# A change to a kernel

A Trainium2 kernel in raw Bass. Each change is traced through the code before it is run; then its result is given, and at the end why.

## The inputs

The reference program's inputs, by name, type and shape:

~~~text
x: float32 [128, 64, 1024]
itok_B_3_7: int32 [128]
itok_B_4_50: int32 [128]
L0_cond_A: float32 [8, 1024, 16]
L0_cond_B: float32 [8, 16, 1024]
L0_attn_bv_q: float32 [4, 256]
L0_attn_bv_k: float32 [4, 256]
L0_attn_bv_v: float32 [4, 256]
L0_cond2_A: float32 [64, 1024, 16]
L0_cond2_B: float32 [64, 16, 1024]
L0_ffn_W_res: float32 [16, 1024]
L0_ffn_W_pre: float32 [4, 1024]
L0_ffn_W_post: float32 [4, 1024]
L0_ffn_H_res_base: float32 [4, 4]
L0_ffn_H_pre_base: float32 [4]
L0_ffn_H_post_base: float32 [4]
L0_ffn_gate: float32 [1]
L0_ffn_W_branch: float32 [256, 256]
~~~

## The kernel

This version passes the check below. Parts that the changes do not touch are left out, as marked.

~~~python
from contextlib import ExitStack
import concourse.bass as bass
from concourse import mybir
ALU = mybir.AluOpType
ACT = mybir.ActivationFunctionType
AX = mybir.AxisListType.X
F32 = mybir.dt.float32
I32 = mybir.dt.int32
U32 = mybir.dt.uint32
P = 128
B, T, D = 128, 64, 1024
H, HD, R = 4, 256, 16
NA1, NA2 = 8, 64
NPAIR = B // 2
NGRP = NPAIR // 4
NBODY = NGRP // 2
NCH = D // P
NLG = 24 + R
TAU = 0.1
EPS = 1.1920929e-07
SCALE = 4.0 * float(HD) ** -0.5
CP = 16
NCHAIN = 2
NBATCH = NPAIR // (CP * NCHAIN)
HALF = 50
PER_BODY = 24
BPB = NBODY // NBATCH
C_ID, C_SEL, C_MQ, C_MR, C_M8, C_M4, C_CAU, C_EYE = 0, 128, 192, 194, 196, 204, 208, 272
NCON = 288
def program(nc, io):
    with ExitStack() as ctx:
        def sb(name, shape, dt=F32):
            return ctx.enter_context(nc.sbuf_tensor(name, shape, dt))
        def sem(name, n=None):
            if n is None:
                return ctx.enter_context(nc.semaphore(name))
            return [ctx.enter_context(nc.semaphore(f"{name}{i}")) for i in range(n)]
        tab_m = nc.dram_tensor("tab_m", [NA1 * R, H * R], F32).ap()
        tab_c = nc.dram_tensor("tab_c", [NA1 * R * NA2, H * R], F32).ap()
        tab_lg = nc.dram_tensor("tab_lg", [NA2 * R, NLG], F32).ap()
        tab_av = nc.dram_tensor("tab_av", [NA1 * R, D], F32).ap()
        tab_t2 = nc.dram_tensor("tab_t2", [NA2, P, HD], F32).ap()
# ... lines 43 to 64 left out
        brow = sb("brow", [P, 2, 2, D])
        bt = sb("bt", [P, 2, 2, NCH, P])
        cbuf = sb("cbuf", [P, 8192])
        a2_tab = cbuf[:, :]
        ut = cbuf[:, 0:4096].rearrange("p (u j c) -> p u j c", u=2, j=4)
        t2 = cbuf[:, 4096:8192].rearrange("p (u k c) -> p u k c", u=2, k=8)
        av = sb("av", [P, 2, D])
        soft = sb("soft", [P, 2, 4, H * T])
        prob = sb("prob", [P, 2, 4, H * T])
        c_stage = soft[:, :, :, :].rearrange("p u j c -> p (u j c)")
        obd = sb("obd", [P, 2, H * P])
        ubuf = sb("ubuf", [P, 2, H * P])
        mbd = sb("mbd", [P, 2, H, P])
        cbd = sb("cbd", [P, 2, H, 4 * R])
        lbd = sb("lbd", [P, 2, 4 * NLG])
        bn1 = sb("bn1", [P, 2, P])
# ... lines 81 to 98 left out
        ps = ctx.enter_context(nc.psum_tensor("ps", [P, 8, 512], F32))
# ... lines 100 to 104 left out
        wbr = ubuf[:, 1, :]
        bvt = sb("bvt", [H, 3, HD])
        bst = sb("bst", [H, 3, HD])
        bal = sb("bal", [H, 4])
        vqc = sb("vqc", [P, 2, 2, H])
        mst = mbd[:, 0, :, :]
        c24 = mbd[0:24, :, :, :].rearrange("p u h c -> p (u h c)")
        ws = av[:, :, :].rearrange("p u (j c) -> p u j c", j=H)
        eps_c = sb("eps_c", [P, 1])
        idx_av = sb("idx_av", [P, 2], U32)
        mout = cbd[:, 0, 0, :]
        lgs = prob[:, 0, :, :].rearrange("p j c -> p (j c)")
        lgo = prob[:, 1, :, :].rearrange("p j c -> p (j c)")
        in_con = sem("in_con"); in_ids = sem("in_ids"); in_a1 = sem("in_a1"); in_b2 = sem("in_b2")
        in_a2 = sem("in_a2"); in_w = sem("in_w"); in_bv = sem("in_bv"); in_h = sem("in_h")
        bind = sem("bind"); bind_t = sem("bind_t"); bind_c = sem("bind_c")
        a1_scaled = sem("a1_scaled"); vrow = sem("vrow"); avt_made = sem("avt_made")
        tm_mm = sem("tm_mm"); tm_mask = sem("tm_mask"); tm_made = sem("tm_made")
        tc_mm = sem("tc_mm"); tc_ev = sem("tc_ev"); tc_out = sem("tc_out")
        tl_mm = sem("tl_mm"); tl_ev = sem("tl_ev"); tl_t = sem("tl_t"); tl_ev2 = sem("tl_ev2")
        tw_mm = sem("tw_mm"); tw_ev = sem("tw_ev")
        tw_out = sem("tw_out", 2)
        tab_out = sem("tab_out"); tg_out = sem("tg_out"); gate_ok = sem("gate_ok")
        gexp = sem("gexp"); link_ok = sem("link_ok"); ix_ok = sem("ix_ok", 2)
        idx_ok = sem("idx_ok"); nx_ok = sem("nx_ok", 2); t2_copy = sem("t2_copy"); zeros_ok = sem("zeros_ok")
        x_in = sem("x_in", 4); b_in = sem("b_in", 2); rows_in = sem("rows_in", 2)
        wt_mm = sem("wt_mm", 2); wt_ok = sem("wt_ok", 2); cp_ok = sem("cp_ok", 2)
        xb_mm = sem("xb_mm", 2); bn_ok = sem("bn_ok", 2);
# ... lines 133 to 146 left out
        f_mm = sem("f_mm", 4); f_ok = sem("f_ok", 4); out_ok = sem("out_ok", 4)
        def bc(ap, axis, shape):
            return ap.unsqueeze(axis).broadcast_to(shape)
        block = ctx.enter_context(nc.Block())
        @block.sync
        def _(sp):
            sp.dma_start(ids[:, :], io["ids2"].unsqueeze(0)).then_inc(in_ids, 16)
            sp.dma_start(bvt[:, :, :], io["bv"].rearrange("k h c -> h k c")).then_inc(in_bv, 16)
            sp.dma_start(con[:, :], io["con"]).then_inc(in_con, 16)
            sp.dma_start(rowno[:, :], io["rowno"]).then_inc(in_con, 16)
            sp.dma_start(id1r[:, :], io["id1r"]).then_inc(in_con, 16)
            sp.dma_start(id2r[:, :], io["id2r"]).then_inc(in_con, 16)
            sp.dma_start(a1c, io["a1c"]).then_inc(in_a1, 16)
            sp.dma_start(a1t, io["a1t"]).then_inc(in_a1, 16)
            sp.dma_start(b2_tab.rearrange("p (i c) -> p i c", i=NA2),
                         io["b2g"].rearrange("i p c -> p i c")).then_inc(in_b2, 16)
            sp.dma_start(wct, io["wct"]).then_inc(in_w, 16)
            sp.dma_start(wbr.rearrange("p (k c) -> p k c", k=2),
                         io["w_branch"].rearrange("(k p) c -> p k c", p=P)).then_inc(in_w, 16)
            sp.dma_start(a2_tab, io["a2c"]).then_inc(in_a2, 16)
            for k, w in enumerate(("h_res", "h_pre", "h_post")):
                n0, n1 = (0, 16, 20, 24)[k:k + 2]
                sp.dma_start(base24[:, n0:n1], bass.AP(io[w].tensor, 0, [[0, P], [1, n1 - n0]])
                             ).then_inc(in_h, 16)
            sp.dma_start(gate[:, 0:1], bass.AP(io["gate"].tensor, 0, [[0, P], [1, 1]])
                         ).then_inc(in_h, 16)
            sp.dma_start(tab_t2[:, 0:H * R, :], io["a2t"]).then_inc(t2_copy, 16)
            sp.wait_ge(avt_made, 2)
            sp.dma_start(tab_av, a1t).then_inc(tab_out, 16)
            sp.wait_ge(tm_made, 1)
            sp.dma_start(tab_m, mout).then_inc(tab_out, 16)
            for k in range(2):
                sp.wait_ge(tc_ev, 8 * (k + 1))
                sp.dma_start(tab_c.rearrange("(p i) c -> p i c", p=P)[:, 32 * k:32 * k + 32, :],
                             c_stage.rearrange("p (i c) -> p i c", c=H * R)).then_inc(tc_out, 16)
                sp.wait_ge(tc_out, 16 * (k + 1))
            sp.wait_ge(tl_ev2, 8)
            sp.dma_start(tab_lg.rearrange("(k p) c -> p k c", p=P)[:, :, 0:24],
                         lgo[:, 0:8 * 24].rearrange("p (k c) -> p k c", c=24)).then_inc(tg_out, 16)
            sp.wait_ge(tl_ev, 3)
            gram = tab_lg.rearrange("(i k s r) c -> k s r i c", k=4, s=2, r=R)
            for k in range(4):
                for s in range(2):
                    p0 = (2 * k + s) * R
                    sp.dma_start(gram[k, s, :, :, 24:NLG],
                                 lgs[p0:p0 + R, 0:256].rearrange("p (i s c) -> p s i c", s=2, c=R)
                                 [:, s]).then_inc(tg_out, 16)
            sp.wait_ge(tc_mm, 16)
            def load_a(body, first=False):
                for u in range(2):
                    if not first:
                        sp.wait_ge(xb_mm[u], 2 * body)
                    for k in range(2):
                        sp.dma_start(xt[:, u, 2 * k:2 * k + 2, :],
                                     io["x"][bass.ds(((body * 2 + u) * 2 + k) * 2, 2)]
                                     .rearrange("n p c -> p n c")).then_inc(x_in[2 * u + k], 16)
            load_a(0, first=True)
# ... lines 204 to 206 left out
            def adapters(u, body):
                return [sp.value_load(ids[0:1, bass.ds((body * 2 + u) * 8 + q, 1)], min_val=0,
                                      max_val=NA2 - 1) for q in range(8)]
            def load_t2(u, i2):
                for q in range(8):
                    sp.dma_start(t2[:, u, q, :],
                                 tab_t2[bass.ds(i2[q], 1)].rearrange("i k c -> (i k) c")
                                 ).then_inc(t2_in[u], 16)
            def load_x(u, body, first=False):
                for k in range(2):
                    if not first:
                        sp.wait_ge(out_ok[2 * u + k], 16 * body)
                    sp.dma_start(xt[:, u, 2 * k:2 * k + 2, :],
                                 io["xrow"][bass.ds(((body * 2 + u) * 2 + k) * 2, 2)]
                                 .rearrange("n p c -> p n c")).then_inc(x_in[2 * u + k], 16)
            def store_c(u, body):
                for k in range(2):
                    for j in (2 * k, 2 * k + 1):
                        sp.wait_ge(f_ok[j], 4 * body + 2 * u + 2)
                    sp.dma_start(io["out"][bass.ds(((body * 2 + u) * 2 + k) * 2, 2)]
                                 .rearrange("n p c -> p n c"),
                                 xt[:, u, 2 * k:2 * k + 2, :]).then_inc(out_ok[2 * u + k], 16)
            for u in range(2):
                sp.wait_ge(xb_mm[u], 2 * NBODY)
                sp.wait_ge(tw_out[u], 16 * 16)
            sp.wait_ge(t2_copy, 16)
            sp.wait_ge(tw_mm, 32)
            for u in range(2):
                load_t2(u, adapters(u, 0))
                load_x(u, 0, first=True)
            with sp.Fori(0, NBODY - 1) as body:
# ... lines 238 to 247 left out
        def _(pe):
            pe.wait_ge(in_con, 64)
            pe.wait_ge(bind, 1)
            for w in range(2):
                for k in range(2):
                    mm = pe.transpose(ps[:, 0, (2 * w + k) * H:(2 * w + k + 1) * H],
                                      bst[:, w, k * P:(k + 1) * P], ident[0:H, 0:H])
            mm.then_inc(bind_t, 1)
            for h in range(H):
                mm = pe.matmul(ps[:, 1 + h // 2, (h % 2) * HD:(h % 2 + 1) * HD],
                               ident[0:H, h:h + 1].broadcast_to([H, P]), bst[:, 1, :],
                               start=True, stop=True)
            mm.then_inc(vrow, 1)
            pe.wait_ge(a1_scaled, 2)
            for h in range(H):
                for k in range(2):
                    c = (2 * h + k) * P
                    mm = pe.matmul(ps[:, 3, h * P:(h + 1) * P], a1qk[:, c:c + P], a1c[:, c:c + P],
                                   start=(k == 0), stop=(k == 1))
            mm.then_inc(tm_mm, 1)
            pe.wait_ge(in_b2, 16)
            b2v = b2_tab.rearrange("p (i k r) -> p i k r", i=NA2, k=NCH)
            n = 0
            for half in range(2):
                for h in range(H):
                    for s in range(2):
                        if n >= 4:
                            pe.wait_ge(tc_ev, n - 3)
                        for k in range(2):
                            c = 2 * h + k
                            mm = pe.matmul(ps[:, 4 + n % 4, 0:HD], a1v[:, c * P:(c + 1) * P],
                                           b2v[:, 32 * half + 16 * s:32 * half + 16 * s + 16, c, :],
                                           start=(k == 0), stop=(k == 1))
                        mm.then_inc(tc_mm, 1)
                        n += 1
            pe.wait_ge(in_w, 32)
# ... lines 284 to 286 left out
            for s in range(2):
                for c in range(NCH):
                    mm = pe.matmul(ps[0:24, s, :], wct[:, c * 24:(c + 1) * 24],
                                   a2_tab[:, c * D + s * 512:c * D + (s + 1) * 512],
                                   start=(c == 0), stop=(c == NCH - 1))
                mm.then_inc(tl_mm, 1)
            for i in range(8):
                for c in range(NCH):
                    for k in range(4):
                        a = a2_tab[:, c * D + (4 * i + k) * 2 * R:c * D + (4 * i + k + 1) * 2 * R]
                        mm = pe.matmul(ps[32 * k:32 * k + 32, 2, i * 2 * R:(i + 1) * 2 * R], a, a,
                                       start=(c == 0), stop=(c == NCH - 1))
            mm.then_inc(tl_mm, 1)
            pe.wait_ge(tl_ev, 2)
            for k in range(8):
                mm = pe.matmul(ps[:, 0, k * 24:(k + 1) * 24],
                               c24[:, k * P:(k + 1) * P], ident[0:24, 0:24],
                               start=True, stop=True)
            mm.then_inc(tl_t, 1)
            pe.wait_ge(tc_ev, 16)
            for g in range(8):
                for j in range(H):
# ... lines 309 to 311 left out
                    for k in range(2):
                        c = 2 * j + k
                        mm = pe.matmul(ps[:, 4 + j, 0:HD],
                                       a2_tab[:, c * D + g * P:c * D + (g + 1) * P],
                                       wbr[:, k * HD:(k + 1) * HD], start=(k == 0), stop=(k == 1))
                    mm.then_inc(tw_mm, 1)
            def turn_b(u, body, first=False):
                pe.wait_ge(b_in[u], 32 * (body + 1))
                for w in range(2):
                    for k in range(2):
                        if not (first and u == 0 and w == 0):
                            pe.wait_ge(wt_ok[k], 4 * body + 2 * u + w)
                        for c in range(4):
                            mm = pe.transpose(ps[:, k, c * P:(c + 1) * P],
                                              brow[:, u, w, (4 * k + c) * P:(4 * k + c + 1) * P],
                                              ident)
                        mm.then_inc(wt_mm[k], 1)
            def xb(u, w, body, first=False):
                if w == 0:
# ... lines 331 to 336 left out
                for c in range(NCH):
                    for j in range(4):
                        mm = pe.matmul(ps[32 * j:32 * j + 32, 2 + u, w * P:(w + 1) * P],
                                       bt[:, u, w, c, 32 * j:32 * j + 32],
                                       xt[:, u, j, c * P:(c + 1) * P],
                                       start=(c == 0), stop=(c == NCH - 1))
                mm.then_inc(xb_mm[u], 1)
            def turn(u, body):
                pe.wait_ge(bn_ok[u], 2 * body + 2)
                pe.transpose(ps[:, 2 + u, 256:384], btc[:, u, 0:P], ident)
            def query(u, body):
                pe.wait_ge(cp_ok[u], body + 1)
                pe.wait_ge(bd_ok[u], 3 * body + 1)
                for h in range(H):
                    mm = pe.matmul(ps[:, 2 + u, h * T:(h + 1) * T], mbd[:, u, h, :],
                                   btc[:, u, P:P + T], start=True, stop=True)
                mm.then_inc(q_mm[u], 1)
            def score(u, body, first=False):
                pe.wait_ge(q_ok[u], body + 1)
                if not (first and u == 0):
                    pe.wait_ge(s_min[1 - u], 2 * body + 2 * u)
                for j in range(4):
                    pe.matmul(ps[:, 4 + j, 0:H * T], btc[32 * j:32 * j + 32, u, 0:P],
                              qt[32 * j:32 * j + 32, u, :], start=True,
                              stop=True).then_inc(s_mm[u], 1)
            def attend(u, body):
                pe.wait_ge(p_ok[u], 2 * body + 2)
                pe.wait_ge(bt_ok[u], body + 1)
                for j in range(4):
                    pe.matmul(ps[32 * j:32 * j + 32, 2 + u, 0:H * T],
                              bn1[:, u, 32 * j:32 * j + 32], prob[:, u, j, :], start=True,
                              stop=True).then_inc(o_mm[u], 1)
            def cross(u, body):
                pe.wait_ge(obd_ok[u], body + 1)
                pe.wait_ge(oc_ok[u], body + 1)
                pe.wait_ge(bd_ok[u], 3 * body + 2)
                for h in range(H):
                    pe.matmul(ps[:, 2 + u, 256:320], obd[:, u, h * P:(h + 1) * P],
                              cbd[:, u, h, :], start=(h == 0), stop=False)
                pe.matmul(ps[:, 2 + u, 256:320], xb2[:, u, :], select, start=False,
                          stop=True).then_inc(c_mm[u], 1)
            def turn2(u, body):
                pe.wait_ge(b2_ok[u], body + 1)
                pe.wait_ge(u2_ok[u], body + 1)
                pe.transpose(ps[:, 2 + u, 320:448], bn2[:, u, :], ident).then_inc(b2t_mm[u], 1)
            def logit(u, body):
                pe.wait_ge(b2t_ok[u], body + 1)
                pe.wait_ge(bd_ok[u], 3 * body + 3)
                pe.matmul(ps[:, 2 + u, 0:4 * NLG], b2t[:, u, :], lbd[:, u, :], start=True,
                          stop=True).then_inc(lg_mm[u], 1)
            def slot(f, b, first=False):
                if f:
                    turn_b(*f, first)
                    xb(f[0], 0, f[1], first)
                if b:
                    attend(*b)
                if f:
                    xb(f[0], 1, f[1])
                if b:
                    cross(*b)
                if f:
                    turn(*f)
                    query(*f)
                if b:
                    turn2(*b)
                if f:
                    score(*f, first)
                if b:
                    logit(*b)
            def body_a(body, first=False, last=False):
                slot((1, body), (0, body), first)
                slot(None if last else (0, body + 1), (1, body))
# ... lines 409 to 416 left out
            def turn_u(u, k, body, first=False):
                for j in (2 * k, 2 * k + 1):
                    n = 4 * u + j
                    pe.wait_ge(u_ok[j % 2], 4 * body + n // 2 + 1)
                    if not (first and n < 2):
                        pe.wait_ge(ut_ok[j % 2], 4 * body + n // 2)
                    for h in range(H):
                        mm = pe.transpose(ps[:, j % 2, h * P:(h + 1) * P],
                                          ubuf[:, j % 2, h * P:(h + 1) * P], ident)
                    mm.then_inc(ut_mm[j % 2], 1)
            def final(u, half, body, first=False):
                if half == 0:
                    pe.wait_ge(t2_in[u], 128 * (body + 1))
                    pe.wait_ge(av_in[u], 16 * (body + 1))
                    pe.wait_ge(ob_ok[u], body + 1)
                for j in range(4):
                    if half == 0 and j < 2:
                        pe.wait_ge(ut_ok[0], 4 * body + 2 * u + j + 1)
                        pe.wait_ge(ut_ok[1], 4 * body + 2 * u + j + 1)
                    if not (first and u == 0 and half == 0):
                        pe.wait_ge(f_ok[j], 4 * body + 2 * u + half)
                    for h in range(2):
                        n = 2 * half + h
                        for q in range(2):
                            pe.matmul(ps[64 * q:64 * q + 64, 4 + j, h * HD:(h + 1) * HD],
                                      ut[:, u, j, n * P + 64 * q:n * P + 64 * q + 64],
                                      t2[:, u, 2 * j + q, :], start=(h == 0), stop=False,
                                      skip_group_check=True)
                for h in range(2):
                    n = 2 * half + h
                    for j in range(4):
                        rows = slice(32 * j, 32 * j + 32)
                        mm = pe.matmul(ps[:, 4 + j, h * HD:(h + 1) * HD],
                                       obd[rows, u, n * P:(n + 1) * P],
                                       av[rows, u, n * HD:(n + 1) * HD], start=False,
                                       stop=True, skip_group_check=True)
                        if h == 1:
                            mm.then_inc(f_mm[j], 1)
            def body_c(body, first=False, last=False):
                final(0, 0, body, first)
                turn_u(1, 0, body)
                final(0, 1, body)
                turn_u(1, 1, body)
                final(1, 0, body)
                if not last:
                    turn_u(0, 0, body + 1)
                final(1, 1, body)
                if not last:
                    turn_u(0, 1, body + 1)
            for u in range(2):
# ... lines 467 to 476 left out
        @block.scalar
        def _(act):
            act.preload_act_table_set("natural_log_exp_and_others")
            for n in range(16):
                act.wait_ge(tc_mm, n + 1)
                half, h, s = n // 8, (n // 2) % 4, n % 2
                if n == 8:
                    act.wait_ge(tc_out, 16)
                dst = c_stage.rearrange("p (i h r) -> p i h r", h=H, r=R)[:, 16 * s:16 * s + 16, h, :]
                act.activation(dst, ps[:, 4 + n % 4, 0:HD].rearrange("p (i r) -> p i r", r=R),
                               ACT.Copy).then_inc(tc_ev, 1)
            act.wait_ge(in_h, 64)
            act.activation(gate[:, 1:2], gate[:, 0:1], ACT.Abs).then_inc(gexp, 1)
            act.wait_ge(gexp, 1)
            act.activation(gate[:, 2:3], gate[:, 1:2], ACT.Exp, scale=-1.0).then_inc(gexp, 1)
            for s in range(2):
                act.wait_ge(tl_mm, s + 1)
                act.activation(c24[:, s * 512:(s + 1) * 512], ps[0:24, s, :], ACT.Copy
                               ).then_inc(tl_ev, 1)
            act.wait_ge(tl_mm, 3)
            act.activation(lgs[:, 0:256], ps[:, 2, 0:256], ACT.Copy).then_inc(tl_ev, 1)
            act.wait_ge(tl_t, 1)
            for k in range(8):
                act.activation(lgo[:, k * 24:(k + 1) * 24], ps[:, 0, k * 24:(k + 1) * 24],
                               ACT.Copy).then_inc(tl_ev2, 1)
            aw = tab_t2.rearrange("i (w j r) c -> w i j r c", w=2, j=H)[1]
            for g in range(8):
                if g >= 2:
                    act.wait_ge(tw_out[g % 2], 16 * 4 * (g // 2))
                for j in range(H):
                    act.wait_ge(tw_mm, 4 * g + j + 1)
                    act.activation(ws[:, g % 2, j, :], ps[:, 4 + j, 0:HD], ACT.Copy
                                   ).then_inc(tw_ev, 1)
                for j in range(H):
                    act.wait_ge(tw_ev, 4 * g + j + 1)
                    act.dma_start(aw[8 * g:8 * g + 8, j], ws[:, g % 2, j, :]
                                  ).then_inc(tw_out[g % 2], 16)
            def copy_b(u, w, body, first=False):
                act.wait_ge(wt_mm[0], 4 * body + 2 * u + w + 1)
                if not first:
                    act.wait_ge(xb_mm[u], 2 * body)
                act.activation(bt[:, u, w, 0:4, :], ps[:, 0, :].rearrange(
                    "p (k c) -> p k c", k=4), ACT.Copy).then_inc(wt_ok[0], 1)
            def turned(u, body, first=False):
                act.wait_ge(q_mm[u], body + 1)
                if not first:
                    act.wait_ge(o_mm[u], 4 * body)
                act.activation(bn1[:, u, :], ps[:, 2 + u, 256:384], ACT.Copy).then_inc(bt_ok[u], 1)
            def query(u, body):
                act.wait_ge(q_mm[u], body + 1)
                act.activation(qt[:, u, :], ps[:, 2 + u, 0:256], ACT.Copy).then_inc(q_ok[u], 1)
            def sigmoid(u, k, body):
                act.wait_ge(s_mm[u], 4 * body + 2 * k + 2)
                w = soft[:, u, 2 * k:2 * k + 2, :]
                e = 2 * body + k + 1
                act.activation(w, ps[:, 4 + 2 * k:6 + 2 * k, 0:H * T], ACT.Abs).then_inc(s_abs[u], 1)
                act.wait_ge(s_abs[u], e)
                act.activation(w, w, ACT.Exp, scale=-1.0).then_inc(s_e[u], 1)
                act.wait_ge(s_e[u], e)
                act.activation(w, w, ACT.Ln, bias=1.0).then_inc(s_ln[u], 1)
            def weight(u, k, body):
                e = 2 * body + k + 1
                act.wait_ge(s_min[u], e)
                w = prob[:, u, 2 * k:2 * k + 2, :]
                act.activation(w, w, ACT.Exp).then_inc(s_exp[u], 1)
            def keep_o(u, body):
                act.wait_ge(o_mm[u], 4 * body + 4)
                act.wait_ge(obd_ok[u], body + 1)
                act.activation(o_all[:, bass.ds(2 * body + u, 1), :],
                               ps[:, 2 + u, 0:H * T].unsqueeze(1), ACT.Copy).then_inc(oc_ok[u], 1)
            def turned2(u, body):
                act.wait_ge(b2t_mm[u], body + 1)
                act.activation(b2t[:, u, :], ps[:, 2 + u, 320:448], ACT.Copy).then_inc(b2t_ok[u], 1)
            def sums(c):
                return st[:, c, :].rearrange("p (t j k) -> p t j k", j=4, k=4)[:, :, :, 3]
            def k_ratio(c, n, batch):
                act.wait_ge(k_dif[c], batch * 99 + n + 1)
                act.activation(rho[:, c, :].rearrange("p (t i j) -> p t i j", i=4, j=4)[:, :, :, 1:4],
                               dif[:, c, 0:3 * CP].rearrange("p (t j) -> p t j", j=3)
                               .unsqueeze(2).broadcast_to([P, CP, 4, 3]), ACT.Exp
                               ).then_inc(k_rho[c], 1)
            def k_steps(m0, m1, nb, batch):
                for m in range(m0, m1):
                    for c in range(NCHAIN):
                        act.wait_ge(k_sum[c], batch * 99 + nb + m + 1)
                        act.activation((lcol if m % 2 == 0 else lrow)[:, c, :]
                                       .rearrange("p (t j) -> p t j", j=4), sums(c), ACT.Ln
                                       ).then_inc(k_ln[c], 1)
                    for c in range(NCHAIN):
                        k_ratio(c, nb + m, batch)
            def k_matrix(c, done):
                z = zz[:, c, :].rearrange("p (t i j) -> p t j i", i=4, j=4)
                act.activation(kc[:, c, :].rearrange("p (t j i) -> p t j i", i=4, j=4), z, ACT.Exp)
                act.activation(kr[:, c, :], zz[:, c, :], ACT.Exp).then_inc(done[c], 1)
# ... lines 571 to 605 left out
            def slot(f, b, first=False, k=lambda m0, m1: None):
                if b:
                    sigmoid(b[0], 0, b[1])
                k(0, 1)
                if f:
                    copy_b(f[0], 0, f[1], first)
                k(1, 2)
                if b:
                    sigmoid(b[0], 1, b[1])
                k(2, 3)
                if f:
                    copy_b(f[0], 1, f[1], first)
                k(3, 4)
                if b:
                    weight(b[0], 0, b[1])
                k(4, 5)
                if b:
                    weight(b[0], 1, b[1])
                k(5, 8)
                if b:
                    keep_o(*b)
                k(8, 10)
                if f:
                    query(*f)
                    turned(*f, first)
                k(10, 11)
                if b:
                    turned2(*b)
                k(11, 12)
            def body_a(body, nb=None, batch=0, first=False, last=False):
                def k(n):
                    if nb is None:
                        return lambda m0, m1: None
                    return lambda m0, m1: k_steps(n + m0, n + m1, nb, batch)
                slot((1, body), (0, body), first, k(0))
                slot(None if last else (0, body + 1), (1, body), False, k(12))
            def turned_u(u, j, body, first=False):
                b, n = j % 2, 4 * u + j
                act.wait_ge(ut_mm[b], 4 * body + n // 2 + 1)
                if not first:
                    act.wait_ge(f_mm[j], 4 * body + 2 * u - 2)
                act.activation(ut[:, u, j, :], ps[:, b, :], ACT.Copy).then_inc(ut_ok[b], 1)
            def body_c(body, nb=None, batch=0, first=False, last=False):
                for n in range(8):
                    if n < 4:
                        turned_u(1, n, body, first)
                    elif not last:
                        turned_u(0, n - 4, body + 1)
                    if nb is not None:
                        k_steps(3 * n, 3 * n + 3, nb, batch)
            slot((0, 0), None, first=True)
            body_a(0, first=True)
            with act.Fori(1, BPB) as i:
                body_a(i)
            k_start(0)
            with act.Fori(0, 2) as i:
                body_a(BPB + i, 1 + i * PER_BODY, 0)
# ... lines 663 to 679 left out
        def _(dve):
# ... lines 681 to 684 left out
            def link(ins):
                n_link[0] += 1
                ins.then_inc(link_ok, 1)
                dve.wait_ge(link_ok, n_link[0])
# ... lines 689 to 724 left out
            dve.tensor_reduce(mout.rearrange("p (h r) -> p h r", h=H),
                              mst.rearrange("p h (i r) -> p h r i", r=R), AX, ALU.add
                              ).then_inc(tm_made, 1)
            idx_m, idx_c, idx_l = (idx[:, :, k] for k in range(3))
            link(dve.scalar_tensor_tensor(out=idx_m, in0=id1r[:, :], scalar=float(R),
# ... lines 730 to 751 left out
            def copy_b(u, w, body, first=False):
                dve.wait_ge(wt_mm[1], 4 * body + 2 * u + w + 1)
                if not first:
                    dve.wait_ge(xb_mm[u], 2 * body)
                dve.tensor_copy(bt[:, u, w, 4:8, :], ps[:, 1, :].rearrange(
                    "p (k c) -> p k c", k=4)).then_inc(wt_ok[1], 1)
            def split(u, body, first=False):
                for w, dst in enumerate((btc, xb2)):
                    dve.wait_ge(xb_mm[u], 2 * body + 2)
                    if not first:
                        dve.wait_ge(c_mm[u], body)
                    dve.tensor_tensor(dst[:, u, 0:P].rearrange("p (q t) -> p q t", q=2),
                                      ps[:, 2 + u, w * P:(w + 1) * P]
                                      .rearrange("p (q t) -> p q t", q=2), mr, ALU.mult
                                      ).then_inc(bn_ok[u], 1)
                dve.wait_ge(bn_ok[u], 2 * body + 1)
                dve.tensor_tensor(btc[:, u, P:P + T], btc[:, u, 0:T], btc[:, u, T:P], ALU.add
                                  ).then_inc(cp_ok[u], 1)
            def minus(u, k, body):
                dve.wait_ge(s_ln[u], 2 * body + k + 1)
                dve.scalar_tensor_tensor(out=prob[:, u, 2 * k:2 * k + 2, :],
                                         in0=ps[:, 4 + 2 * k:6 + 2 * k, 0:H * T], scalar=0.0,
                                         in1=soft[:, u, 2 * k:2 * k + 2, :], op0=ALU.min,
                                         op1=ALU.subtract).then_inc(s_min[u], 1)
            def diag_o(u, body):
                dve.wait_ge(o_mm[u], 4 * body + 4)
                dve.tensor_tensor(obd[:, u, :].rearrange("p (h q t) -> p h q t", h=H, q=2),
                                  bc(ps[:, 2 + u, 0:256].rearrange("p (h t) -> p h t", h=H), 2,
                                     [P, H, 2, T]),
                                  con[:, C_MR:C_MR + 2].unsqueeze(1).unsqueeze(3)
                                  .broadcast_to([P, H, 2, T]), ALU.mult).then_inc(obd_ok[u], 1)
            def u2(u, body):
                dve.wait_ge(c_mm[u], body + 1)
                v = ps[:, 2 + u, 256:320].rearrange("p (j r) -> p j r", r=R)
                dve.tensor_tensor(bn2[:, u, :].rearrange("p (j q r) -> p j q r", q=2, r=R),
                                  bc(v, 2, [P, 4, 2, R]), mq, ALU.mult).then_inc(b2_ok[u], 1)
                dve.tensor_copy(u2_all[:, bass.ds((2 * body + u) * 4, 4), :], v
                                ).then_inc(u2_ok[u], 1)
# ... lines 790 to 802 left out
            def k_diff(c, n, batch, row):
                dve.wait_ge(k_ln[c], batch * 99 + n + 1)
                src = (lrow if row else lcol)[:, c, :].rearrange("p (t j) -> p t j", j=4)
                dve.tensor_tensor(dif[:, c, 0:3 * CP].rearrange("p (t j) -> p t j", j=3),
                                  src[:, :, 1:4], src[:, :, 0:3], ALU.subtract
                                  ).then_inc(k_dif[c], 1)
            def k_scan(c, n, batch, row):
                dve.wait_ge(k_rho[c], batch * 99 + n)
                dve.tensor_tensor_scan(st[:, c, :], rho[:, c, :], (kr if row else kc)[:, c, :],
                                       0.0, ALU.mult, ALU.add).then_inc(k_sum[c], 1)
            def k_steps(m0, m1, nb, batch):
                for m in range(m0, m1):
                    for c in range(NCHAIN):
                        k_scan(c, nb + m, batch, m % 2 == 1)
                    for c in range(NCHAIN):
                        k_diff(c, nb + m, batch, m % 2 == 1)
# ... lines 819 to 925 left out
            def slot(f, b, first=False, k=lambda m0, m1: None):
                k(0, 1)
                if f:
                    copy_b(f[0], 0, f[1], first)
                k(1, 2)
                if b:
                    minus(b[0], 0, b[1])
                k(2, 3)
                if f:
                    copy_b(f[0], 1, f[1], first)
                k(3, 4)
                if b:
                    minus(b[0], 1, b[1])
                k(4, 7)
                if b:
                    diag_o(*b)
                k(7, 9)
                if f:
                    split(*f, first)
                k(9, 10)
                if b:
                    u2(*b)
                k(10, 12)
                if b:
                    logits(*b, first)
            def body_a(body, nb=None, batch=0, first=False, last=False):
                def k(n):
                    if nb is None:
                        return lambda m0, m1: None
                    return lambda m0, m1: k_steps(n + m0, n + m1, nb, batch)
                slot((1, body), (0, body), first, k(0))
                slot(None if last else (0, body + 1), (1, body), False, k(12))
            def add(u, half, j, body):
                dve.wait_ge(f_mm[j], 4 * body + 2 * u + half + 1)
                if half == 0:
                    dve.wait_ge(x_in[2 * u + j // 2], 16 * (NBODY + body + 1))
                v = xt[:, u, j, half * 512:(half + 1) * 512]
                dve.tensor_tensor(v, v, ps[:, 4 + j, :], ALU.add).then_inc(f_ok[j], 1)
            def body_c(body, nb=None, batch=0):
                for n in range(16):
                    add(n // 8, n // 4 % 2, n % 4, body)
                    if nb is not None:
                        k_steps(3 * n // 2, 3 * (n + 1) // 2, nb, batch)
            slot((0, 0), None, first=True)
            body_a(0, first=True)
            with dve.Fori(1, BPB) as i:
                body_a(i)
            k_start(0)
            with dve.Fori(0, 2) as i:
                body_a(BPB + i, 1 + i * PER_BODY, 0)
# ... lines 976 to 989 left out
        def _(pool):
            def fetch_b(u):
                for w, src in enumerate(("b1r", "b2r")):
                    pool.indirect_dma_start(
                        brow[:, u, w, :], None, io[src],
                        bass.IndirectOffsetOnAxis(idx_now[:, u, 2 * w:2 * w + 1], 0)
                        ).then_inc(b_in[u], 16)
            def fetch_rows(u):
                for k, (dst, tab) in enumerate(((m_g, tab_m), (c_g, tab_c), (lg_g, tab_lg))):
                    pool.indirect_dma_start(dst[:, u, :], None, tab,
                                            bass.IndirectOffsetOnAxis(idx_now[:, u, k:k + 1], 0)
                                            ).then_inc(rows_in[u], 16)
            pool.wait_ge(idx_ok, 2)
            for u in range(2):
                pool.tensor_copy(idx_now[:, u, :], idx[:, u, :]).then_inc(nx_ok[u], 1)
                pool.wait_ge(nx_ok[u], 1)
                fetch_b(u)
            pool.wait_ge(tab_out, 32)
            pool.wait_ge(tc_out, 32)
            pool.wait_ge(tg_out, 144)
            fetch_rows(0)
            fetch_rows(1)
            m8 = con[:, C_M8:C_M8 + 8]
            m4 = con[:, C_M4:C_M4 + 4]
            def spread_m(u, body, first=False):
                pool.wait_ge(rows_in[u], 48 * (body + 1))
                if not first:
                    pool.wait_ge(q_mm[u], body)
                pool.tensor_tensor(mbd[:, u, :, :].rearrange("p h (k r) -> p h k r", r=R),
                                   bc(m_g[:, u, :].rearrange("p (h r) -> p h r", r=R), 2,
                                      [P, H, 8, R]),
                                   m8.unsqueeze(1).unsqueeze(3).broadcast_to([P, H, 8, R]),
                                   ALU.mult).then_inc(bd_ok[u], 1)
# ... lines 1023 to 1035 left out
            def mask(u, k, body):
                pool.wait_ge(s_exp[u], 2 * body + k + 1)
                v = prob[:, u, 2 * k:2 * k + 2, :].rearrange("p j (h t) -> p (j h) t", h=H)
                pool.tensor_tensor(v, v, bc(con[:, C_CAU:C_CAU + T], 1, [P, 2 * H, T]), ALU.mult
                                   ).then_inc(p_ok[u], 1)
            def next_rows(u, body, first):
                pool.wait_ge(b_in[u], 32 * (body + 1))
                for k in range(2):
                    pool.wait_ge(wt_mm[k], 4 * body + 2 * u + 2)
                pool.tensor_copy(idx_now[:, u, :], idx[:, bass.ds(2 * body + 2 + u, 1), :]
                                 .rearrange("p g k -> p (g k)")).then_inc(nx_ok[u], 1)
                pool.wait_ge(nx_ok[u], body + 2)
                pool.wait_ge(bd_ok[u], 3 * (body + 1))
            def slot(f, b, first=False, fetch=True):
                if f:
                    spread_m(*f, first)
                    spread_cl(*f, first)
                    if fetch:
                        next_rows(*f, first)
                if b:
                    mask(b[0], 0, b[1])
                    mask(b[0], 1, b[1])
                if f and fetch:
                    fetch_b(f[0])
                    fetch_rows(f[0])
            def body_a(body, first=False, last=False, next_last=False):
                slot((1, body), (0, body), first, fetch=not last)
                slot(None if last else (0, body + 1), (1, body), fetch=not next_last)
# ... lines 1064 to 1069 left out
            def attn_rows(u, body, first=False):
                g = bass.ds(2 * body + u, 1)
                if not first:
                    pool.wait_ge(f_mm[3], 4 * body + 2 * u - 2)
                    pool.wait_ge(av_in[u], 16 * body)
                pool.tensor_copy(idx_av[:, u:u + 1], idx[:, g, 0]).then_inc(ix_ok[u], 1)
# ... lines 1076 to 1084 left out
            def spread_u2(u, j, body, first=False):
                b, n = j % 2, 4 * u + j
                pair = bass.ds((2 * body + u) * 4 + j, 1)
                if not (first and n < 2):
                    pool.wait_ge(ut_mm[b], 4 * body + n // 2)
                pool.tensor_tensor(ubuf[:, b, :].rearrange("p (k r) -> p k r", r=R),
                                   bc(d_all[:, pair, :].rearrange("p g k -> p (g k)"), 2,
                                      [P, 32, R]),
                                   u2_all[:, pair, :].broadcast_to([P, 32, R]), ALU.mult
                                   ).then_inc(u_ok[b], 1)
            def rows_and_u(u, body, first=False):
                for j in range(4):
                    spread_u2(u, j, body, first)
                attn_rows(u, body, first)
            def body_c(body, first=False, last=False):
                rows_and_u(1, body, first)
                if not last:
                    rows_and_u(0, body + 1)
            for u in range(2):
                pool.wait_ge(c_mm[u], NBODY)
                pool.wait_ge(oc_ok[u], NBODY)
                pool.wait_ge(u2_ok[u], NBODY)
                pool.wait_ge(tw_out[u], 16 * 16)
            for batch in range(NBATCH):
                for c in range(NCHAIN):
                    pool.wait_ge(d_ok[c], 2 * (batch + 1))
                b0, first = batch * BPB, batch == 0
                rows_and_u(0, b0, first)
                body_c(b0, first)
# ... lines 1114 to 1131 left out
def kernel(**inputs):
# ... lines 1133 to 1139 left out
    i1, i2 = v["itok_B_3_7"], v["itok_B_4_50"]
    def rows(i):
        return np.repeat(i.reshape(NGRP, 8).T, R, axis=0)
    def by_channel(w):
        return w.reshape(w.shape[0], R, NCH, P).transpose(0, 3, 2, 1)
# ... lines 1145 to 1162 left out
    io = {k: nc.dram_tensor(f"in_{k}", a.shape, mybir.dt.from_np(a.dtype), kind="ExternalInput").ap()
          for k, a in arrays.items()}
    io["out"] = nc.dram_tensor("out", (NPAIR, P, D), F32, kind="ExternalOutput").ap()
# ... lines 1166 to 1169 left out
~~~

## The check

Each version is built for the chip and then run in the instruction-level simulator with its race detector on. The run must end, and the outputs must be finite and agree with the reference within bounds. A version can fail by a data race, a semaphore race, a deadlock, NaN or inf, wrong values, a read of memory that it has not written, or a refusal by the build. The simulator fills memory that was never written with NaN and refuses most reads of bytes that still belong to an earlier tile.

## Change 1, to the kernel above

~~~diff
--- before.py
+++ after.py
@@ -71,7 +71,7 @@
         av = sb("av", [P, 2, D])
         soft = sb("soft", [P, 2, 4, H * T])
         prob = sb("prob", [P, 2, 4, H * T])
-        c_stage = soft[:, :, :, :].rearrange("p u j c -> p (u j c)")
+        c_stage = bt[:, :, :, :, :].rearrange("p u w k c -> p (u w k c)")
         obd = sb("obd", [P, 2, H * P])
         ubuf = sb("ubuf", [P, 2, H * P])
         mbd = sb("mbd", [P, 2, H, P])
@@ -109,7 +109,9 @@
         vqc = sb("vqc", [P, 2, 2, H])
         mst = mbd[:, 0, :, :]
         c24 = mbd[0:24, :, :, :].rearrange("p u h c -> p (u h c)")
-        ws = av[:, :, :].rearrange("p u (j c) -> p u j c", j=H)
+        ws = [av[:, u, :].rearrange("p (j c) -> p j c", j=H) for u in range(2)]
+        ws += [soft[:, u, :, :].rearrange("p j c -> p (j c)").rearrange("p (j c) -> p j c", j=H)
+               for u in range(2)]
         eps_c = sb("eps_c", [P, 1])
         idx_av = sb("idx_av", [P, 2], U32)
         mout = cbd[:, 0, 0, :]
@@ -170,16 +172,12 @@
                              ).then_inc(in_h, 16)
             sp.dma_start(gate[:, 0:1], bass.AP(io["gate"].tensor, 0, [[0, P], [1, 1]])
                          ).then_inc(in_h, 16)
-            sp.dma_start(tab_t2[:, 0:H * R, :], io["a2t"]).then_inc(t2_copy, 16)
             sp.wait_ge(avt_made, 2)
             sp.dma_start(tab_av, a1t).then_inc(tab_out, 16)
             sp.wait_ge(tm_made, 1)
             sp.dma_start(tab_m, mout).then_inc(tab_out, 16)
-            for k in range(2):
-                sp.wait_ge(tc_ev, 8 * (k + 1))
-                sp.dma_start(tab_c.rearrange("(p i) c -> p i c", p=P)[:, 32 * k:32 * k + 32, :],
-                             c_stage.rearrange("p (i c) -> p i c", c=H * R)).then_inc(tc_out, 16)
-                sp.wait_ge(tc_out, 16 * (k + 1))
+            sp.wait_ge(tc_ev, 16)
+            sp.dma_start(tab_c.rearrange("(p i) c -> p (i c)", p=P), c_stage).then_inc(tc_out, 16)
             sp.wait_ge(tl_ev2, 8)
             sp.dma_start(tab_lg.rearrange("(k p) c -> p k c", p=P)[:, :, 0:24],
                          lgo[:, 0:8 * 24].rearrange("p (k c) -> p k c", c=24)).then_inc(tg_out, 16)
@@ -191,6 +189,7 @@
                     sp.dma_start(gram[k, s, :, :, 24:NLG],
                                  lgs[p0:p0 + R, 0:256].rearrange("p (i s c) -> p s i c", s=2, c=R)
                                  [:, s]).then_inc(tg_out, 16)
+            sp.dma_start(tab_t2[:, 0:H * R, :], io["a2t"]).then_inc(t2_copy, 16)
             sp.wait_ge(tc_mm, 16)
             def load_a(body, first=False):
                 for u in range(2):
@@ -429,29 +428,30 @@
                     pe.wait_ge(t2_in[u], 128 * (body + 1))
                     pe.wait_ge(av_in[u], 16 * (body + 1))
                     pe.wait_ge(ob_ok[u], body + 1)
-                for j in range(4):
-                    if half == 0 and j < 2:
-                        pe.wait_ge(ut_ok[0], 4 * body + 2 * u + j + 1)
-                        pe.wait_ge(ut_ok[1], 4 * body + 2 * u + j + 1)
-                    if not (first and u == 0 and half == 0):
-                        pe.wait_ge(f_ok[j], 4 * body + 2 * u + half)
+                for k in range(2):
+                    if half == 0:
+                        pe.wait_ge(ut_ok[0], 4 * body + 2 * u + k + 1)
+                        pe.wait_ge(ut_ok[1], 4 * body + 2 * u + k + 1)
+                    for j in (2 * k, 2 * k + 1):
+                        if not (first and u == 0 and half == 0):
+                            pe.wait_ge(f_ok[j], 4 * body + 2 * u + half)
+                        for h in range(2):
+                            n = 2 * half + h
+                            for q in range(2):
+                                pe.matmul(ps[64 * q:64 * q + 64, 4 + j, h * HD:(h + 1) * HD],
+                                          ut[:, u, j, n * P + 64 * q:n * P + 64 * q + 64],
+                                          t2[:, u, 2 * j + q, :], start=(h == 0), stop=False,
+                                          skip_group_check=True)
                     for h in range(2):
                         n = 2 * half + h
-                        for q in range(2):
-                            pe.matmul(ps[64 * q:64 * q + 64, 4 + j, h * HD:(h + 1) * HD],
-                                      ut[:, u, j, n * P + 64 * q:n * P + 64 * q + 64],
-                                      t2[:, u, 2 * j + q, :], start=(h == 0), stop=False,
-                                      skip_group_check=True)
-                for h in range(2):
-                    n = 2 * half + h
-                    for j in range(4):
-                        rows = slice(32 * j, 32 * j + 32)
-                        mm = pe.matmul(ps[:, 4 + j, h * HD:(h + 1) * HD],
-                                       obd[rows, u, n * P:(n + 1) * P],
-                                       av[rows, u, n * HD:(n + 1) * HD], start=False,
-                                       stop=True, skip_group_check=True)
-                        if h == 1:
-                            mm.then_inc(f_mm[j], 1)
+                        for j in (2 * k, 2 * k + 1):
+                            rows = slice(32 * j, 32 * j + 32)
+                            mm = pe.matmul(ps[:, 4 + j, h * HD:(h + 1) * HD],
+                                           obd[rows, u, n * P:(n + 1) * P],
+                                           av[rows, u, n * HD:(n + 1) * HD], start=False,
+                                           stop=True, skip_group_check=True)
+                            if h == 1:
+                                mm.then_inc(f_mm[j], 1)
             def body_c(body, first=False, last=False):
                 final(0, 0, body, first)
                 turn_u(1, 0, body)
@@ -480,9 +480,8 @@
             for n in range(16):
                 act.wait_ge(tc_mm, n + 1)
                 half, h, s = n // 8, (n // 2) % 4, n % 2
-                if n == 8:
-                    act.wait_ge(tc_out, 16)
-                dst = c_stage.rearrange("p (i h r) -> p i h r", h=H, r=R)[:, 16 * s:16 * s + 16, h, :]
+                i0 = 32 * half + 16 * s
+                dst = c_stage.rearrange("p (i h r) -> p i h r", h=H, r=R)[:, i0:i0 + 16, h, :]
                 act.activation(dst, ps[:, 4 + n % 4, 0:HD].rearrange("p (i r) -> p i r", r=R),
                                ACT.Copy).then_inc(tc_ev, 1)
             act.wait_ge(in_h, 64)
@@ -501,15 +500,15 @@
                                ACT.Copy).then_inc(tl_ev2, 1)
             aw = tab_t2.rearrange("i (w j r) c -> w i j r c", w=2, j=H)[1]
             for g in range(8):
-                if g >= 2:
-                    act.wait_ge(tw_out[g % 2], 16 * 4 * (g // 2))
+                if g >= 4:
+                    act.wait_ge(tw_out[g % 2], 16 * 4 * (g // 2 - 1))
                 for j in range(H):
                     act.wait_ge(tw_mm, 4 * g + j + 1)
-                    act.activation(ws[:, g % 2, j, :], ps[:, 4 + j, 0:HD], ACT.Copy
+                    act.activation(ws[g % 4][:, j, :], ps[:, 4 + j, 0:HD], ACT.Copy
                                    ).then_inc(tw_ev, 1)
                 for j in range(H):
                     act.wait_ge(tw_ev, 4 * g + j + 1)
-                    act.dma_start(aw[8 * g:8 * g + 8, j], ws[:, g % 2, j, :]
+                    act.dma_start(aw[8 * g:8 * g + 8, j], ws[g % 4][:, j, :]
                                   ).then_inc(tw_out[g % 2], 16)
             def copy_b(u, w, body, first=False):
                 act.wait_ge(wt_mm[0], 4 * body + 2 * u + w + 1)
@@ -653,6 +652,9 @@
                         turned_u(0, n - 4, body + 1)
                     if nb is not None:
                         k_steps(3 * n, 3 * n + 3, nb, batch)
+            act.wait_ge(tc_out, 16)
+            for k in range(2):
+                act.wait_ge(tw_out[k], 16 * 16)
             slot((0, 0), None, first=True)
             body_a(0, first=True)
             with act.Fori(1, BPB) as i:
@@ -966,6 +968,7 @@
                     add(n // 8, n // 4 % 2, n % 4, body)
                     if nb is not None:
                         k_steps(3 * n // 2, 3 * (n + 1) // 2, nb, batch)
+            dve.wait_ge(tc_out, 16)
             slot((0, 0), None, first=True)
             body_a(0, first=True)
             with dve.Fori(1, BPB) as i:
@@ -1005,7 +1008,7 @@
                 pool.wait_ge(nx_ok[u], 1)
                 fetch_b(u)
             pool.wait_ge(tab_out, 32)
-            pool.wait_ge(tc_out, 32)
+            pool.wait_ge(tc_out, 16)
             pool.wait_ge(tg_out, 144)
             fetch_rows(0)
             fetch_rows(1)
~~~

### Trace

1. The hunks, in diff order.
 - `c_stage` becomes a flat view of `bt`; it was a view of `soft`.
 - `ws` becomes a list of four [P, 4, 256] views: two halves of `av`, two of `soft`.
 - SP: the `t2_copy` DMA moves from before `avt_made` to after the `gram` stores. The two-trip `tab_c` store loop becomes a single DMA after `tc_ev` 16, and `tc_out` totals 16.
 - PE `final`: the j loop is regrouped into pairs k; banks 4..7, `ut_ok`, `f_ok`, `f_mm`.
 - ScalarE: `n == 8` wait removed; `dst` index is `i0`; the staging wait moves to `g >= 4`; slot is `g % 4`; semaphore is still `tw_out[g % 2]`.
 - ScalarE, before `slot((0, 0), ...)`: waits on `tc_out` 16 and both `tw_out` at 256. VectorE: wait on `tc_out` 16. Pool: `tc_out` 32 becomes 16.

2. Shape of the new `c_stage`. `bt` is [P, 2, 2, 8, 128], 4096 floats per partition. `i0 = 32 * half + 16 * s` takes 0, 16, 32, 48, so with `c = H * R = 64` columns the last element is 64*64 = 4096. Each `dst` is [P, 16, 16], matching the PSUM source view. `tab_c` is [8192, 64], and `(p i) c -> p (i c)` with p = 128 gives 4096 per row, with the same i order as before. All 16 ScalarE copies together fill every column before the store. Shapes close.

3. Does anything touch `bt` while the store reads it? The printed writers are ScalarE `copy_b` and VectorE `copy_b`; the reader is PE `xb`. Both writers now sit behind `wait_ge(tc_out, 16)` on their own engine, placed ahead of the first `slot`. One DMA feeds `tc_out`, so 16 is its full completion count. PE reads `bt` only after `copy_b`. Aliases of `bt` could be among the definitions left out (81 to 104, where `a1c`, `a1v`, `wct` probably are), and those lines do not decide here. On the printed lines this closes.

4. Can the new `tc_out` waits deadlock? SP reaches the store after `avt_made`, `tm_made` and `tc_ev` 16. ScalarE produces all 16 `tc_ev` before its new wait, and PE paces its `tc_mm` groups only by `tc_ev`. The `n == 8` wait is gone because the second half has its own columns. `tm_made` comes from VectorE ahead of its new wait. No cycle appears.

5. The moved `t2_copy` store. It fills `tab_t2[:, 0:64, :]`, while ScalarE stores go through index w = 1, rows 64..127. The regions are disjoint. SP later waits `t2_copy` 16 before `load_t2`. It closes.

6. `final` regrouped, first trip u = 0, half = 0, body = 0. For k = 0 the waits are `ut_ok[0]`, `ut_ok[1]` >= 1, covering j = 0 and 1; for k = 1 they are >= 2, covering j = 2 and 3. In bank 4+j the order is still: h = 0 with `start=True` for both q, h = 1 without, then the two `av` matmuls. The h = 0 matmuls clear both 64-partition halves, and the h = 1 columns are then overwritten on clear bits, the behaviour the Trainium skill's PSUM page gives for a bank's first group. Neighbouring row tiles j and j+1 write different banks. `f_mm[3]` is still the last increment. For the last trip u = 1, half = 1, `f_ok[j] >= 4 * body + 3` covers the preceding three adds. Nothing breaks.

7. The staging slots. `ws[2]` and `ws[3]` lie in `soft[:, 0]` and `soft[:, 1]`, 4*256 = 1024 floats each. `sigmoid` writes `soft` only after both `tw_out` reach 256, and each receives four groups of four DMAs at 16, i.e. 256. `av` keeps Pool's wait of 16*16. The end of staging closes.

8. Reuse inside staging, by trips:
 - g = 0: four DMAs from `ws[0]`, each `then_inc(tw_out[0], 16)`.
 - g = 1: `ws[1]`, `tw_out[1]`.
 - g = 2: `g >= 4` is false, so no wait; four DMAs from `ws[2]`, again on `tw_out[0]`.
 - g = 3: the same on `tw_out[1]` from `ws[3]`.
 - g = 4: `wait_ge(tw_out[0], 16 * 4 * (4 // 2 - 1))` = 64, then ScalarE overwrites `ws[0]`.

 Question: do the 64 counts prove that group 0's four stores have landed? At that wait up to eight DMAs, worth 128, feed `tw_out[0]`: four of g = 0 and four of g = 2. Only group 0 is meant.

9. Test by looking for an order between the two groups. Between the g = 0 and g = 2 stores ScalarE runs only `tw_mm` and `tw_ev` waits, which track matmuls and copies, not DMA completion. Both groups are issued on the ScalarE queue. The Trainium skill's DMA page states that completion is not FIFO per issuing engine, and that two in-flight DMAs sharing one semaphore can let a wait pass on the later one's engine increments. So 64 can be made partly of g = 2's increments while a g = 0 store still reads `ws[0]`.

10. Compare the earlier form. There g = 2 waited 64 with only group 0 issued on `tw_out[0]`, and g = 4 waited 128 with exactly groups 0 and 2 issued. Each wait equalled the full count issued, so it was unambiguous. The new form lacks that: g = 5 waits 64 of 128 issued on `tw_out[1]`; g = 6 waits 128 with 192 issued; g = 7 the same. Four slots are tracked by two counters. The final 256 waits are exact, but they come after the reuse.

11. What follows from that. The first fault in program order is the wait at g = 4, which different increments can satisfy. The overwrite of `ws[0]` against a store still reading it is the data race that depends on it. The ambiguity is present on every schedule where the code reaches g = 4 with both groups unproven, since nothing waited for either; the actual corruption is only possible.

12. Weighing. The `bt` staging, the single `tab_c` store, the moved `t2_copy` and the regrouped `final` close on the printed lines. The staging wait does not. The forecast is a semaphore race on `tw_out[0]` at g = 4, with a data race on `ws[0]` as the second reading of the same fault.

Verdict before the run: it fails with a semaphore race (chance of passing: 9 in 100).

### Result

The version failed with a data race.

~~~text
RaceCondition: Single-core race (core 0)
WRITE(mbd) without proper synchronization with prior op READ(mbd) which is DVE instruction #22, but this WRITE is only synchronized with DVE instructions through #20.
Prior Instruction I-5460 : DVE TensorReduce wait:S[link_ok]>=11 out=[dt.float32@cbd_set:[[512, 128], [1, 64]]] in=[dt.float32@mbd_set:[[1024, 128], [128, 4], [1, 16], [16, 8]]] op=AluOpType.add axis=AxisListType.X  update:S[tm_made]++1
Current Instruction I-3211 : ACT Activation wait:S[tl_mm]>=1 out=[dt.float32@mbd_set:[[1024, 24], [1, 512]]] in=[dt.float32@ps_set:[[4096, 24], [1, 512]], 0, 1, 0] func=ActivationFunctionType.Copy  update:S[tl_ev]++1
~~~

## Trying a fix

DVE instruction #22 (I-5460, `tm_made`) reads `mst`, a view of `mbd`. ScalarE's I-3211 writes `c24` over the same tensor after `tl_mm` 1, but is ordered only behind DVE #20. The removed `act.wait_ge(tc_out, 16)` at `n == 8` had closed this: SP issued the first `tab_c` store only after `tm_made` 1, so its completion also proved the reduce finished. A repair must give ScalarE that order before `c24`; waiting on `tm_made` there does so without holding up the `tc_ev` copies. Separately, steps 8 to 10 hold: at g = 4 and 5 the count 64 can mix two groups' increments, and g = 6 and 7 repeat this. Waiting for all 128 issued makes both counts exact and covers all four slots.

~~~diff
--- before.py
+++ after.py
@@ -489,4 +489,5 @@
             act.wait_ge(gexp, 1)
             act.activation(gate[:, 2:3], gate[:, 1:2], ACT.Exp, scale=-1.0).then_inc(gexp, 1)
+            act.wait_ge(tm_made, 1)
             for s in range(2):
                 act.wait_ge(tl_mm, s + 1)
@@ -501,6 +502,6 @@
             aw = tab_t2.rearrange("i (w j r) c -> w i j r c", w=2, j=H)[1]
             for g in range(8):
-                if g >= 4:
-                    act.wait_ge(tw_out[g % 2], 16 * 4 * (g // 2 - 1))
+                if g in (4, 5):
+                    act.wait_ge(tw_out[g % 2], 16 * 8)
                 for j in range(H):
                     act.wait_ge(tw_mm, 4 * g + j + 1)
~~~

`tm_made` orders the `c24` write after the reduce, and SP already waits on the same count; no printed cycle arises. At g = 4 and 5 exactly eight stores feed each `tw_out`; program order then covers g = 6 and 7, and the final 256 totals stay valid for every waiter. The remaining risk is another order that `tc_out` supplied to a left-out alias, or one in the regrouped `final`; the printed lines show none, so a pass is likely. Chance of passing: 82 in 100.

The patched version passed the check.

The pass confirms that the `tm_made` wait orders the reported pair. It is a cure, as the reduce itself signals `tm_made`; the patched version was not run on a chip. The `tw_out` hunk was not tested alone. It adds some order: g = 4 and 5 need only groups 0 and 1, yet wait for groups 2 and 3 too, giving up that overlap. "Every waiter" guesses at left-out lines; those printed are ScalarE, SP and Pool.

## Why change 1 failed

The rule comes from the architecture page of the Trainium skill: engines run independently, and unsynchronised access to shared memory is a real hazard. `mst = mbd[:, 0, :, :]` and `c24 = mbd[0:24, :, :, :]` share bytes, and `tl_mm` does not say that the reduce has read `mst`. Before the change, `tc_out` ordered the pair without naming it. A chip could put wrong values in `tab_m`; not run.

The trace in hindsight. Step 4 missed the fault. It says the `n == 8` wait is gone "because the second half has its own columns", and asks only whether the new waits deadlock, never what else the deleted wait ordered. Listing SP's lines before the `tc_out` store shows `sp.wait_ge(tm_made, 1)`, and `c24` and `mst` are both printed views of `mbd`; step 4 names `tm_made`, but no step visited the two views.

Step 11 is therefore false in calling the wait at g = 4 the first fault: the `c24` copy precedes it on ScalarE. Step 12 is false in saying that the `bt` staging closes on the printed lines, because that part of the change drops the wait that ordered the accesses to `mbd`. Its forecast puts a semaphore race on `tw_out[0]` first and a data race only as a second reading, on `ws[0]`, which is not the buffer that the run reported. Step 3 also claims that PE reads `bt` only after `copy_b`, though the opening waits of `xb` are not printed.

The finding of steps 8 to 10 on `tw_out` is sound: group 2's increments are ordered neither after the wait at g = 4 nor after the increments of group 0 that it means to count. Neither run shows it, since the first stopped at `mbd` and the patched version no longer has it: at g = 4 and 5 it waits for all 128 issued on that semaphore.

To carry over. When a wait is deleted, for whatever reason, list every access and wait that preceded its increments on the signalling engine, and check each later access, under any alias, that leaned on that order.
